# A change to a kernel

A Trainium2 kernel in raw Bass. Each change is traced through the code before it is run; then its result is given, and at the end why.

## The inputs

From the reference program:

~~~python
kernel_name = 'mk_adj_resnorm_d2_adj_r2_64f22c'
_drawn_inputs = setup_inputs
def setup_inputs(seed: int=0):
    np.random.seed(seed)
    _w = jnp.asarray
    def _rec_inputs():
        import jax
        import jax.numpy as jnp
        _gk = jax.random.key(seed)
        x = -0.0005207 + 1.001 * jax.random.normal(jax.random.fold_in(_gk, 1), (8192, 128), jnp.float32)
        _a = jax.random.bernoulli(jax.random.fold_in(_gk, 2), 0.000488281, (8192, 8192))
        _a = jnp.logical_or(_a, jnp.swapaxes(_a, -1, -2))
        _a = jnp.logical_or(_a, jnp.eye(8192, dtype=bool))
        _af = _a.astype(jnp.float32)
        _af = _af * jax.random.uniform(jax.random.fold_in(_gk, 3), (8192, 8192), jnp.float32, 0.05, 1)
        adj = _af
        return (x, adj)
    x, adj = _rec_inputs()
    def _L0_gnn_setup():
        import jax, jax.numpy as jnp
        import numpy as np
        N, F, OUT = (4096, 128, 128)
        key = jax.random.key(seed)
        k1, k2, k3, k4 = jax.random.split(key, 4)
        features = jax.random.normal(k1, (N, F), dtype=jnp.float32)
        adj = jax.random.uniform(k2, (N, N), dtype=jnp.float32)
        gain = float(np.sqrt(2.0))
        b_n = gain * np.sqrt(6.0 / (F + F))
        neigh_W = jax.random.uniform(k3, (F, F), dtype=jnp.float32, minval=-b_n, maxval=b_n)
        b_l = gain * np.sqrt(6.0 / (2 * F + OUT))
        lin_W = jax.random.uniform(k4, (OUT, 2 * F), dtype=jnp.float32, minval=-b_l, maxval=b_l)
        return {'features': features, 'adj': adj, 'neigh_W': neigh_W, 'lin_W': lin_W}
    _L0_gnn_all = _L0_gnn_setup()
    _L0_gnn_in = {k: v for k, v in _L0_gnn_all.items() if k in ('neigh_W', 'lin_W')}
    del _L0_gnn_all
    def _L1_gnn_setup():
        import jax, jax.numpy as jnp
        import numpy as np
        N_NODES = 8192
        D_FEAT = 128
        key = jax.random.key(seed)
        k1, k2, k3, k4 = jax.random.split(key, 4)
        X = jax.random.normal(k1, (N_NODES, D_FEAT), dtype=jnp.float32)
        A_hat = jax.random.uniform(k2, (N_NODES, N_NODES), dtype=jnp.float32) / N_NODES
        w = jax.random.uniform(k3, (N_NODES,), dtype=jnp.float32)
        W_agg = jax.random.normal(k4, (D_FEAT, D_FEAT), dtype=jnp.float32) / np.sqrt(D_FEAT)
        return {'X': X, 'A_hat': A_hat, 'w': w, 'W_agg': W_agg}
    _L1_gnn_all = _L1_gnn_setup()
    _L1_gnn_in = {k: v for k, v in _L1_gnn_all.items() if k in ('w', 'W_agg')}
    del _L1_gnn_all
    return {'x': x, 'adj': adj, 'L0_gnn_neigh_W': _L0_gnn_in['neigh_W'], 'L0_gnn_lin_W': _L0_gnn_in['lin_W'], 'L1_gnn_w': _L1_gnn_in['w'], 'L1_gnn_W_agg': _L1_gnn_in['W_agg']}
def setup_inputs(seed=0):
    import zlib
    import numpy as np
    out = dict(_drawn_inputs(seed))
    spreads = {}
    factors = {}
    for name, (base, spread) in spreads.items():
        noise = np.random.default_rng([zlib.crc32(name.encode()), seed]).standard_normal(out[name].shape)
        drawn = base * np.exp(spread * noise) if base else spread * noise
        out[name] = jnp.asarray(drawn.astype(out[name].dtype))
    for name, factor in factors.items():
        out[name] = (out[name] * factor).astype(out[name].dtype)
    return out
~~~

## The kernel

This version passes the check below. Parts that the changes do not touch are left out, as marked.

~~~python
from contextlib import ExitStack
import concourse.bass as bass
from concourse import mybir
ALU = mybir.AluOpType
ACT = mybir.ActivationFunctionType
F32 = mybir.dt.float32
F32R = mybir.dt.float32r
P = 128
NODES = 8192
FEAT = 128
LAST = FEAT - 1
BLOCK = 512
CHUNKS = NODES // P
BLOCKS = NODES // BLOCK
SUBS = BLOCK // P
TILE_CHUNKS = SUBS
TILES = CHUNKS // TILE_CHUNKS
TILE_COLS = TILE_CHUNKS * BLOCK
RING = 4
LATE_SLOTS = 8
EARLY_SLOTS = 2
HI_BUFS = 2
LO_BUFS = 2
EPS = 1e-5
FIRST_SHARING = 1
FIRST_PARTIAL = 2
MOST_SHARED = 11
HALVES = 2
FINE = 3
HALF_COLS = TILE_COLS // HALVES
HALF_CHUNKS = TILE_CHUNKS // HALVES
BLOCKS_FIRST = 2
WARM = 4, 3
def shared(b):
    return max(0, min(b - 1, MOST_SHARED))
def layer0_tiles(b):
    if b == BLOCKS - 1:
        return list(range(TILES))
    return list(range(shared(b), TILES)) + list(range(shared(b)))
LAYER1_ROWS = [0] + [b for pair in zip(range(BLOCKS - 1, BLOCKS // 2, -1), range(1, BLOCKS // 2)) for b in pair]
LAYER1_ROWS.append(BLOCKS // 2)
ROWS = [(0, b, layer0_tiles(b)) for b in range(BLOCKS)] + [(1, b, list(range(shared(b), TILES))) for b in LAYER1_ROWS]
JOBS = [(r, tile) for r, (_, _, tiles) in enumerate(ROWS) for tile in tiles]
ROW_END = []
for _, _, row_tiles in ROWS:
    ROW_END.append((ROW_END[-1] if ROW_END else 0) + len(row_tiles))
ROW_START = [0] + ROW_END[:-1]
LAST_L0 = BLOCKS - 1
def early_blocks(early):
    last = BLOCKS - (EARLY_SLOTS - 1 - early) * SUBS - 1
    return last - SUBS + 1, last
# ... lines 52 to 58 left out
    for late in range(LATE_SLOTS):
# ... lines 60 to 66 left out
        at, slot = free_at.pop(0)
# ... lines 68 to 71 left out
        elif slot in until:
# ... lines 73 to 82 left out
PLACES = place_tiles()
ACT_STEPS = {
    0: {2: "sums", 3: "partial", 4: "scale", 9: "std", 12: "x1 hi"},
    1: {5: "relu a", 6: "relu b", 10: "std", 11: "norm a", 12: "norm b"},
}
DVE_STEPS = {
    0: {3: "inverse", 5: "y", 6: "stats a", 7: "stats b", 9: "rstd", 10: "norm a", 11: "norm b", 12: "x1 lo"},
    1: {2: "add", 3: "x1", 6: "y", 7: "stats a", 8: "stats b", 9: "vare", 10: "rstd"},
}
PE_STEPS = {0: {1: "turn"}, 1: {2: "turn"}, "moved": {}}
MOVED_ROWS = range(BLOCKS - 1)
SQUARE = 32
SQUARES = P // SQUARE
ACT_STEPS["moved"] = {3: "partial", 13: "scale", 18: "std", 24: "x1 hi"}
DVE_STEPS["moved"] = {2: "squares", 11: "inverse", 14: "y", 15: "stats a", 16: "stats b", 19: "rstd", 20: "norm a",
                      21: "norm b", 26: "x1 lo"}
def kind(r):
    if r == len(ROWS) - 2:
        return "ahead"
    return "moved" if r in MOVED_ROWS else ROWS[r][0]
def turned_before(r):
    return sum(1 for q in range(r) if q not in MOVED_ROWS)
def moved_before(r):
    return sum(1 for q in range(r) if q in MOVED_ROWS)
ACT_STEPS["ahead"] = {5: "relu a", 6: "relu b", 9: "std", 10: "norm a", 11: "norm b"}
DVE_STEPS["ahead"] = {2: "add", 3: "x1", 6: "y", 7: "stats", 8: "vare", 9: "rstd"}
PE_STEPS["ahead"] = {2: "turn"}
TAIL = 13
LAST_ROW = len(ROWS) - 1
LAST_JOB = len(JOBS) - 1
ENDS = 2
END_COLS = BLOCK // ENDS
END_SUBS = SUBS // ENDS
def steps_due(steps, p):
    return [(r, steps[kind(r)][p + 1 - ROW_END[r]]) for r in range(LAST_ROW) if p + 1 - ROW_END[r] in steps[kind(r)]]
def graph_two_layers(nc, adj_tiles, xT, neigh_W, lin_WT, w_nodes, W_agg, partials, out):
    with ExitStack() as ctx:
        def sb(name, shape, dt=F32):
            return ctx.enter_context(nc.sbuf_tensor(name, shape, dt))
        def bank(name):
            return ctx.enter_context(nc.psum_tensor(name, [P, BLOCK], F32))
        def sem(name):
            return ctx.enter_context(nc.semaphore(name))
        ring = sb("ring", [P, RING, TILE_COLS])
        adj_hi = sb("adj_hi", [P, HI_BUFS, TILE_COLS], F32R)
        adj_lo = sb("adj_lo", [P, LO_BUFS, TILE_COLS], F32R)
        with nc.sbuf_tensor("late_ring", [P, LATE_SLOTS, TILE_COLS], F32) as late_ring:
            pass
        h = sb("h", [P, CHUNKS, 2, FEAT], F32R)
        h_hi, h_lo = h[:, :, 0, :], h[:, :, 1, :]
        with nc.sbuf_tensor("residual", [P, CHUNKS, FEAT], F32) as residual_sb:
            pass
        x1_hi = sb("x1_hi", [P, CHUNKS, FEAT], F32R)
        with nc.sbuf_tensor("x_cols", [P, BLOCKS, BLOCK], F32) as x_cols:
            pass
        x1_lo = sb("x1_lo", [P, CHUNKS, FEAT], F32R)
        x1_hi_flat = x1_hi[:, :, :].rearrange("p c f -> p (c f)")
        x1_lo_flat = x1_lo[:, :, :].rearrange("p c f -> p (c f)")
        agg_w = sb("agg_w", [P, FEAT])
        w_sb = sb("w_sb", [P, CHUNKS])
        ident = sb("ident", [P, FEAT])
        gate = sb("gate", [P, CHUNKS])
        keep = sb("keep", [P, CHUNKS])
        eps_kept = sb("eps_kept", [P, CHUNKS])
        with nc.sbuf_tensor("setup", [P, 4, FEAT], F32) as setup:
            pass
        sumT = sb("sumT", [P, BLOCK])
        neigh_w = setup[:, 0, :]
        lin_w = setup[:, 1:3, :]
        lin_shift = setup[:, 3, :]
        stage = sb("stage", [P, SUBS, FEAT])
        with nc.sbuf_tensor("first_w", [P, FEAT], F32) as first_w:
            pass
        partial_in = sb("partial_in", [P, BLOCK])
        part = sb("part", [P, SUBS, FEAT])
        with nc.sbuf_tensor("first_w_split", [P, 2, 2 * FEAT], F32R) as first_w_split:
# ... lines 159 to 165 left out
        stats = sb("stats", [P, SUBS, 3])
        vare = sb("vare", [P, SUBS])
        std = sb("std", [P, SUBS])
        rstd = sb("rstd", [P, SUBS])
        shift = sb("shift", [P, SUBS])
        acc = [bank("acc0"), bank("acc1")]
        turned = bank("turned")
        resid = bank("resid")
        h_ps = ctx.enter_context(nc.psum_tensor("h_ps", [P, 2, TILE_CHUNKS, 2, FEAT], F32))
        acc_partial = [h_ps[:, 1, 2 * n:2 * n + 2, :, :].rearrange("p c w f -> p (c w f)") for n in range(2)]
        moved_v = partial_in[:, :].rearrange("p (s f) -> p s f", s=SUBS)
        stage_flat = stage[:, :, :].rearrange("p s f -> p (s f)")
        part_flat = part[:, :, :].rearrange("p s f -> p (s f)")
        y_flat = [b[:, :, :].rearrange("p s f -> p (s f)") for b in y]
        turned_v = turned[:, :].rearrange("p (s f) -> p s f", s=SUBS)
        end_turned = [turned_v, resid[:, :].rearrange("p (s f) -> p s f", s=SUBS)]
        mean, spread = stats[:, :, 1], stats[:, :, 2]
        weights_in = sem("weights_in")
        agg_w_in = sem("agg_w_in")
        w_in = sem("w_in")
        neigh_in = sem("neigh_in")
# ... lines 187 to 191 left out
        out_done = sem("out_done")
# ... lines 193 to 226 left out
        hi_used = sem("hi_used")
        tile_used = sem("tile_used")
        sum_copied = sem("sum_copied")
        sum_added = sem("sum_added")
        partial_copied = sem("partial_copied")
        turned_made = sem("turned_made")
        squares_made = sem("squares_made")
        squares_moved = sem("squares_moved")
        part_made = sem("part_made")
        deg_made = sem("deg_made")
        inv_made = sem("inv_made")
        residual_made = sem("residual_made")
        y_made = sem("y_made")
        stats_made = sem("stats_made")
        vare_made = sem("vare_made")
        std_made = sem("std_made")
        rstd_made = sem("rstd_made")
        shift_made = sem("shift_made")
        normed_made = sem("normed_made")
        out_made = sem("out_made")
        x1_hi_made = sem("x1_hi_made")
        x1_lo_made = sem("x1_lo_made")
        def raw(slot):
            if slot >= RING + LATE_SLOTS:
                first, last = early_blocks(slot - RING - LATE_SLOTS)
                return x_cols[:, first:last + 1, :].rearrange("p b c -> p (b c)")
            return ring[:, slot, :] if slot < RING else late_ring[:, slot - RING, :]
        def job_of(p):
            r, tile = JOBS[p]
            layer, b, _ = ROWS[r]
            return r, layer, b, tile, layer == 0 and tile < shared(b)
        block = ctx.enter_context(nc.Block())
        @block.sync
        def _(sp):
            sp.dma_start(lin_w[:, :, :], lin_WT).then_inc(weights_in, 16)
            for t in range(BLOCKS_FIRST):
                sp.dma_start(x_cols[:, t, :], xT[:, t * BLOCK:(t + 1) * BLOCK]).then_inc(x_in[t], 16)
            for p in range(len(JOBS)):
                _, layer, b, tile, _ = job_of(p)
                slot, _, free = PLACES[p]
                if free is not None and free[0] == "split":
                    sp.wait_ge(lo_made, free[1])
                elif free is not None and free[0] == "projected":
                    sp.wait_ge(h_summed, free[1])
                elif free is not None:
                    sp.wait_ge(tile_used, free[1])
                if p < FINE:
                    for n in range(HALVES):
                        cols = slice(n * HALF_COLS, (n + 1) * HALF_COLS)
                        sp.dma_start(raw(p)[:, cols], adj_tiles[p, :, cols]).then_inc(first_in[p * HALVES + n], 16)
                else:
                    sp.dma_start(raw(slot), adj_tiles[b * TILES + tile, :, :]).then_inc(tile_in[slot], 16)
                if p + 2 < TILES:
                    t = p + 2
                    sp.dma_start(x_cols[:, t, :], xT[:, t * BLOCK:(t + 1) * BLOCK]).then_inc(x_in[t], 16)
                if p == RING:
                    sp.dma_start(agg_w[:, :], W_agg).then_inc(agg_w_in, 16)
            last = LAYER1_ROWS[-1]
            sp.wait_ge(end_normed, 1)
            sp.dma_start(out[:, last * SUBS + END_SUBS:(last + 1) * SUBS, :],
                         stage[:, END_SUBS:SUBS, :]).then_inc(last_out_done, 16)
            sp.wait_ge(last_out_done, 16 * ENDS)
        @block.gpsimd
        def _(pool):
            nc.gpsimd.memset(ident[:, :], 0.0).then_inc(ident_zero, 1)
            nc.gpsimd.memset(eps[:, :], EPS).then_inc(eps_made, 1)
            nc.gpsimd.memset(part[:, :, LAST:FEAT], 0.0).then_inc(zero_made, 1)
            nc.gpsimd.memset(h_hi[:, :, LAST:FEAT].bitcast(F32), 1.0)
            nc.gpsimd.memset(h_lo[:, :, LAST:FEAT].bitcast(F32), 0.0).then_inc(ones_made, 1)
            pool.wait_ge(ident_zero, 1)
            nc.gpsimd.affine_select(out=ident[:, :], in_=ident[:, :], compare_op=ALU.not_equal, fill=1.0, base=0,
                                    pattern=[[-1, FEAT]], channel_multiplier=1).then_inc(ident_made, 1)
            for r in range(BLOCKS):
                if r in MOVED_ROWS:
                    pool.wait_ge(squares_made, moved_before(r + 1))
                    if r:
                        pool.wait_ge(part_made, r)
                    squares = sumT[:, :].rearrange("p (s n) -> p s n", s=SUBS)
                    for feats in range(SQUARES):
                        fr = slice(feats * SQUARE, (feats + 1) * SQUARE)
                        for some in range(SQUARES):
                            nr = slice(some * SQUARE, (some + 1) * SQUARE)
                            done = nc.gpsimd.tensor_copy(moved_v[nr, :, fr], squares[fr, :, nr])
                    done.then_inc(squares_moved, 1)
                if r >= FIRST_PARTIAL:
                    n = r - FIRST_PARTIAL
                    pool.wait_ge(partial_copied, n + 1)
                    pool.dma_start(partials[n, :, :], stage_flat).then_inc(partial_stored, 16)
            pool.wait_ge(partial_stored, 16 * (BLOCKS - FIRST_PARTIAL))
            for i, b in enumerate(LAYER1_ROWS):
                if shared(b):
                    pool.wait_ge(sum_added, i)
                    pool.wait_ge(part_made, BLOCKS)
                    pool.dma_start(partial_in[:, :], partials[b - FIRST_PARTIAL, :, :]).then_inc(partial_loaded, 16)
                if i:
                    before = LAYER1_ROWS[i - 1]
                    pool.wait_ge(out_made, i)
                    pool.dma_start(out[:, before * SUBS:(before + 1) * SUBS, :], stage[:, :, :]).then_inc(out_done, 16)
            pool.wait_ge(out_done, 16 * (BLOCKS - 1))
        @block.scalar
        def _(act):
            act.dma_start(neigh_w[:, :], neigh_W).then_inc(neigh_in, 16)
            act.dma_start(w_sb[:, :], w_nodes).then_inc(w_in, 16)
            nc.scalar.preload_act_table(ACT.Sigmoid)
            def input_hi(t):
                act.wait_ge(x_in[t], 16)
                nc.scalar.copy(x1_hi_flat[:, t * BLOCK:(t + 1) * BLOCK], x_cols[:, t, :]).then_inc(x_hi_made, 1)
            def project_hi(t):
                act.wait_ge(h_summed, t + 1)
                chunks = slice(t * TILE_CHUNKS, (t + 1) * TILE_CHUNKS)
                nc.scalar.copy(h_hi[:, chunks, 0:LAST], h_ps[:, t % 2, :, 0, 0:LAST]).then_inc(h_hi_made, 1)
            def residual(t):
                act.wait_ge(h_lo_made, t + 1)
                nc.scalar.copy(residual_sb[:, t * TILE_CHUNKS:(t + 1) * TILE_CHUNKS, :],
                               h_ps[:, t % 2, :, 1, :]).then_inc(resid_made, 1)
            def finish(r, step):
                layer, b, _ = ROWS[r]
                i = r - BLOCKS
                if step == "sums":
                    act.wait_ge(tile_used, ROW_END[r])
                    if turned_before(r):
                        act.wait_ge(turned_made, turned_before(r))
                    if r - 1 in MOVED_ROWS:
                        act.wait_ge(squares_moved, moved_before(r))
                    nc.scalar.copy(sumT[:, :], acc[r % 2][:, :]).then_inc(sum_copied, 1)
                elif step == "partial" and shared(b):
                    act.wait_ge(tile_used, ROW_END[r])
                    if b > FIRST_PARTIAL:
                        act.wait_ge(partial_stored, 16 * (b - FIRST_PARTIAL))
                    nc.scalar.copy(stage_flat, acc_partial[b % 2]).then_inc(partial_copied, 1)
                elif step == "scale":
                    act.wait_ge(inv_made, b + 1)
                    if r:
                        act.wait_ge(y_made, r)
                    for s in range(SUBS):
                        sums = moved_v if r in MOVED_ROWS else turned_v
                        done = nc.scalar.activation(part[:, s, 0:LAST], sums[:, s, 0:LAST], ACT.Copy,
                                                    scale=inv_deg[:, s:s + 1])
                    done.then_inc(part_made, 1)
                elif step in ("relu a", "relu b"):
                    act.wait_ge(turned_made, turned_before(r + 1))
                    act.wait_ge(y_made, r)
                    for s in (0, 1) if step == "relu a" else (2, 3):
                        done = nc.scalar.activation(part[:, s, :], turned_v[:, s, :], ACT.Relu,
                                                    scale=gate[:, b * SUBS + s:b * SUBS + s + 1])
                    if step == "relu b":
                        done.then_inc(part_made, 1)
                elif step == "std" and layer == 0:
                    act.wait_ge(eps_made, 1)
                    act.wait_ge(stats_made, r + 1)
                    nc.scalar.activation(std[:, :], spread, ACT.Sqrt, bias=eps[:, :], scale=1.0 / FEAT).then_inc(std_made, 1)
                elif step == "std":
                    act.wait_ge(vare_made, i + 1)
                    nc.scalar.activation(std[:, :], vare[:, :], ACT.Sqrt).then_inc(std_made, 1)
                elif step == "x1 hi":
                    act.wait_ge(normed_made, b + 1)
                    nc.scalar.copy(x1_hi[:, b * SUBS:(b + 1) * SUBS, :], y[r % 2][:, :, :]).then_inc(x1_hi_made, 1)
                elif step in ("norm a", "norm b"):
                    act.wait_ge(shift_made, i + 1)
                    if i == 0:
                        act.wait_ge(partial_stored, 16 * (BLOCKS - FIRST_PARTIAL))
                    else:
                        act.wait_ge(out_done, 16 * i)
                    for s in (0, 1) if step == "norm a" else (2, 3):
                        done = nc.scalar.activation(stage[:, s, :], y[r % 2][:, s, :], ACT.Identity,
                                                    bias=shift[:, s:s + 1], scale=rstd[:, s:s + 1])
                    if step == "norm b":
                        done.then_inc(out_made, 1)
            def first_cast(p, n):
                act.wait_ge(first_in[p * HALVES + n], 16)
                cols = slice(n * HALF_COLS, (n + 1) * HALF_COLS)
                return nc.scalar.copy(adj_hi[:, p % HI_BUFS, cols], raw(p)[:, cols])
            act.wait_ge(m_made, 1)
            nc.scalar.copy(first_w_hi[:, FEAT:2 * FEAT], first_w[:, :]).then_inc(m_hi_made, 1)
            input_hi(0)
            act.wait_ge(g_summed, 1)
            nc.scalar.copy(first_w_hi[:, 0:FEAT], turned[:, 0:FEAT]).then_inc(first_w_hi_made, 1)
            act.wait_ge(w_in, 16)
            nc.scalar.activation(gate[:, :], w_sb[:, :], ACT.Sigmoid).then_inc(gate_made, 1)
# ... lines 406 to 409 left out
            residual(0)
            input_hi(2)
            for p in range(1, len(JOBS) + TAIL):
                if p < len(JOBS):
                    slot, loads, _ = PLACES[p]
                    if 0 < p < TILES:
                        project_hi(p)
                    if p == ROW_END[0] + 6:
                        nc.scalar.preload_act_table(ACT.Sqrt)
                    if p >= HI_BUFS:
                        act.wait_ge(hi_used, p - HI_BUFS + 1)
                        act.wait_ge(lo_made, p - HI_BUFS + 1)
                    if p < FINE:
                        first_cast(p, 0).then_inc(first_hi_made, 1)
                        first_cast(p, 1).then_inc(hi_made, 1)
                    else:
                        act.wait_ge(tile_in[slot], 16 * loads)
                        nc.scalar.copy(adj_hi[:, p % HI_BUFS, :], raw(slot)).then_inc(hi_made, 1)
                    if p < TILES - 2:
                        residual(p)
# ... lines 430 to 439 left out
            for e in range(ENDS):
# ... lines 441 to 446 left out
                done.then_inc(half_relu, 1)
            act.wait_ge(vare_made, BLOCKS)
            nc.scalar.activation(std[:, :], vare[:, :], ACT.Sqrt).then_inc(std_made, 1)
            act.wait_ge(out_done, 16 * (BLOCKS - 1))
            act.wait_ge(shift_made, BLOCKS)
            for s in range(END_SUBS):
                done = nc.scalar.activation(stage[:, s, :], ybuf[:, s, :], ACT.Identity, bias=shift[:, s:s + 1],
                                            scale=rstd[:, s:s + 1])
            done.then_inc(half_normed, 1)
            act.wait_ge(half_normed, 1)
            act.dma_start(out[:, last * SUBS:last * SUBS + END_SUBS, :], stage[:, 0:END_SUBS, :]).then_inc(last_out_done, 16)
        @block.vector
        def _(dve):
            dve.wait_ge(weights_in, 16)
            nc.vector.tensor_scalar(lin_shift, lin_w[:, 1, :], lin_w[:, 1, LAST:FEAT], None, ALU.subtract).then_inc(lin_shifted, 1)
            dve.wait_ge(ident_made, 1)
            nc.vector.tensor_tensor(first_w[:, :], lin_w[:, 0, :], ident[:, :], ALU.add).then_inc(m_made, 1)
            dve.wait_ge(m_hi_made, 1)
            nc.vector.tensor_tensor(first_w_lo[:, FEAT:2 * FEAT], first_w[:, :], first_w_hi[:, FEAT:2 * FEAT].bitcast(F32),
                                    ALU.subtract)
            def gates():
                dve.wait_ge(gate_made, 1)
                nc.vector.tensor_scalar(keep[:, :], gate[:, :], -1.0, 2.0, ALU.mult, ALU.add).then_inc(kept_made, 1)
                dve.wait_ge(kept_made, 1)
                nc.vector.reciprocal(keep[:, :], keep[:, :]).then_inc(inv_kept_made, 1)
                dve.wait_ge(inv_kept_made, 1)
                nc.vector.tensor_tensor(gate[:, :], gate[:, :], keep[:, :], ALU.mult).then_inc(gate_scaled, 1)
                nc.vector.scalar_tensor_tensor(out=eps_kept[:, :], in0=keep[:, :], scalar=EPS, in1=keep[:, :],
                                               op0=ALU.mult, op1=ALU.mult)
            def input_lo(t):
                dve.wait_ge(x_hi_made, t + 1)
                nc.vector.tensor_tensor(x1_lo_flat[:, t * BLOCK:(t + 1) * BLOCK], x_cols[:, t, :],
                                        x1_hi_flat[:, t * BLOCK:(t + 1) * BLOCK].bitcast(F32), ALU.subtract).then_inc(x_lo_made, 1)
            def project_lo(t):
                dve.wait_ge(h_hi_made, t + 1)
                chunks = slice(t * TILE_CHUNKS, (t + 1) * TILE_CHUNKS)
                nc.vector.tensor_tensor(h_lo[:, chunks, 0:LAST], h_ps[:, t % 2, :, 0, 0:LAST],
                                        h_hi[:, chunks, 0:LAST].bitcast(F32), ALU.subtract).then_inc(h_lo_made, 1)
            def finish(r, step):
                layer, b, _ = ROWS[r]
                i = r - BLOCKS
                nodes = slice(b * SUBS, (b + 1) * SUBS)
                if step == "squares":
                    dve.wait_ge(tile_used, ROW_END[r])
                    if turned_before(r):
                        dve.wait_ge(turned_made, turned_before(r))
                    if moved_before(r):
                        dve.wait_ge(squares_moved, moved_before(r))
                    nc.vector.transpose(sumT[:, :], acc[r % 2][:, :]).then_inc(squares_made, 1)
                elif step == "inverse":
                    if r in MOVED_ROWS:
                        dve.wait_ge(squares_moved, moved_before(r + 1))
                    else:
                        dve.wait_ge(turned_made, turned_before(r + 1))
                    if r:
                        dve.wait_ge(part_made, r)
                    nc.vector.tensor_scalar(deg1[:, :], (moved_v if r in MOVED_ROWS else turned_v)[:, :, LAST], 1.0, None, ALU.add).then_inc(deg_made, 1)
                    dve.wait_ge(deg_made, b + 1)
                    nc.vector.reciprocal(inv_deg[:, :], deg1[:, :]).then_inc(inv_made, 1)
                elif step == "add":
                    dve.wait_ge(tile_used, ROW_END[r])
                    dve.wait_ge(turned_made, turned_before(r))
                    if shared(b):
                        dve.wait_ge(partial_loaded, 16 * sum(1 for c in LAYER1_ROWS[:i + 1] if shared(c)))
                        nc.vector.tensor_tensor(sumT[:, :], acc[r % 2][:, :], partial_in[:, :], ALU.add).then_inc(sum_added, 1)
                    else:
                        nc.vector.tensor_copy(sumT[:, :], acc[r % 2][:, :]).then_inc(sum_added, 1)
                elif step == "x1":
                    dve.wait_ge(x1_lo_made, b + 1)
                    if i >= 2:
                        dve.wait_ge(out_made, i - 1)
                    nc.vector.tensor_tensor(y[r % 2][:, :, :], x1_hi[:, nodes, :].bitcast(F32),
                                            x1_lo[:, nodes, :].bitcast(F32), ALU.add).then_inc(residual_made, 1)
                elif step == "y":
                    dve.wait_ge(part_made, r + 1)
                    if layer == 0:
                        dve.wait_ge(zero_made, 1)
                        dve.wait_ge(resid_made, b + 1)
                        nc.vector.tensor_tensor(y[r % 2][:, :, :], residual_sb[:, nodes, :], part[:, :, :],
                                                ALU.add).then_inc(y_made, 1)
                    else:
                        dve.wait_ge(residual_made, i + 1)
                        nc.vector.tensor_tensor(y_flat[r % 2], y_flat[r % 2], part_flat, ALU.add).then_inc(y_made, 1)
                elif step in ("stats", "stats a", "stats b"):
                    dve.wait_ge(y_made, r + 1)
# ... lines 532 to 536 left out
                elif step == "vare":
                    dve.wait_ge(stats_made, r + 1)
                    nc.vector.scalar_tensor_tensor(out=vare[:, :], in0=spread, scalar=1.0 / FEAT, in1=eps_kept[:, nodes],
                                                   op0=ALU.mult, op1=ALU.add).then_inc(vare_made, 1)
                elif step == "rstd":
                    dve.wait_ge(std_made, r + 1)
                    nc.vector.reciprocal(rstd[:, :], std[:, :]).then_inc(rstd_made, 1)
                    if layer:
                        dve.wait_ge(rstd_made, r + 1)
# ... lines 546 to 558 left out
            def first_split(p, n):
                cols = slice(n * HALF_COLS, (n + 1) * HALF_COLS)
                return nc.vector.tensor_tensor(adj_lo[:, p % LO_BUFS, cols], raw(p)[:, cols],
                                               adj_hi[:, p % HI_BUFS, cols].bitcast(F32), ALU.subtract)
# ... lines 563 to 596 left out
            ybuf = y[LAST_ROW % 2]
            dve.wait_ge(turned_made, turned_before(LAST_ROW))
            dve.wait_ge(partial_loaded, 16 * sum(1 for c in LAYER1_ROWS if shared(c)))
            dve.wait_ge(tile_used, LAST_JOB)
            nc.vector.tensor_tensor(sumT[:, :], acc[LAST_ROW % 2][:, :], partial_in[:, :], ALU.add).then_inc(sum_added, 1)
            dve.wait_ge(sum_added, BLOCKS)
            for e in range(ENDS):
                cols = slice(e * END_COLS, (e + 1) * END_COLS)
                dve.wait_ge(half_summed, e + 1)
                nc.vector.tensor_tensor(sumT[:, cols], sumT[:, cols], acc_partial[e][:, cols], ALU.add).then_inc(half_added, 1)
                if e == 0:
                    dve.wait_ge(x1_lo_made, last + 1)
                    dve.wait_ge(out_made, BLOCKS - 2)
                    nc.vector.tensor_tensor(ybuf[:, :, :], x1_hi[:, nodes, :].bitcast(F32),
                                            x1_lo[:, nodes, :].bitcast(F32), ALU.add).then_inc(residual_made, 1)
            dve.wait_ge(residual_made, BLOCKS)
            for e in range(ENDS):
                subs = slice(e * END_SUBS, (e + 1) * END_SUBS)
                dve.wait_ge(half_relu, e + 1)
                nc.vector.tensor_tensor(ybuf[:, subs, :], ybuf[:, subs, :], part[:, subs, :], ALU.add).then_inc(half_y, 1)
                dve.wait_ge(half_y, e + 1)
                nc.vector.bn_stats(stats[:, subs, :].rearrange("p s k -> p (s k)"),
                                   ybuf[:, subs, :].rearrange("p s f -> p f s")).then_inc(half_stats, 1)
            dve.wait_ge(half_stats, ENDS)
            nc.vector.scalar_tensor_tensor(out=vare[:, :], in0=spread, scalar=1.0 / FEAT, in1=eps_kept[:, nodes],
                                           op0=ALU.mult, op1=ALU.add).then_inc(vare_made, 1)
            dve.wait_ge(std_made, LAST_ROW + 1)
            nc.vector.reciprocal(rstd[:, :], std[:, :]).then_inc(rstd_made, 1)
            dve.wait_ge(rstd_made, LAST_ROW + 1)
            nc.vector.scalar_tensor_tensor(out=shift[:, :], in0=mean, scalar=-1.0, in1=rstd[:, :],
                                           op0=ALU.mult, op1=ALU.mult).then_inc(shift_made, 1)
            dve.wait_ge(out_done, 16 * (BLOCKS - 1))
            for s in range(END_SUBS, SUBS):
                done = nc.vector.tensor_scalar(stage[:, s, :], ybuf[:, s, :], stats[:, s, 1:2], rstd[:, s:s + 1],
# ... lines 631 to 633 left out
        def _(pe):
            def warm(count):
                for _ in range(count):
                    nc.tensor.matmul(resid[:, 0:FEAT], ident[:, :], ident[:, :], start=True, stop=True)
# ... lines 638 to 640 left out
            pe.wait_ge(neigh_in, 16)
            nc.tensor.matmul(turned[:, 0:FEAT], neigh_w[:, :], lin_shift, start=True, stop=True).then_inc(g_summed, 1)
            warm(WARM[1])
            pe.wait_ge(first_w_hi_made, 1)
            def project(t):
                if t >= 2:
                    pe.wait_ge(resid_made, t - 1)
                    pe.wait_ge(h_lo_made, t - 1)
                pe.wait_ge(x_hi_made, t + 1)
                for s in range(TILE_CHUNKS):
                    at = t * BLOCK + s * P
                    for n, (stay, move) in enumerate(((x1_hi_flat, first_w_hi), (x1_lo_flat, first_w_hi), (x1_hi_flat, first_w_lo))):
                        if s == 0 and n == 1:
                            pe.wait_ge(x_lo_made, t + 1)
                        if t == 0 and s == 0 and n == 2:
                            pe.wait_ge(first_w_lo_made, 1)
                        done = nc.tensor.matmul(h_ps[:, t % 2, s, :, :].rearrange("p w f -> p (w f)"), stay[:, at:at + P],
                                                move, start=(n == 0), stop=(n == 2))
                done.then_inc(h_summed, 1)
            def turn(r):
                layer, b, _ = ROWS[r]
                if r:
                    pe.wait_ge(y_made, r)
                if layer == 0:
                    pe.wait_ge(ident_made, 1)
                    pe.wait_ge(sum_copied, turned_before(b + 1))
                    for s in range(SUBS):
                        done = nc.tensor.transpose(turned_v[:, s, :], sumT[:, s * P:(s + 1) * P], ident[:, :])
                else:
                    pe.wait_ge(agg_w_in, 16)
                    pe.wait_ge(sum_added, r - BLOCKS + 1)
                    for s in range(SUBS):
                        done = nc.tensor.matmul(turned_v[:, s, :], sumT[:, s * P:(s + 1) * P], agg_w[:, :],
                                                start=True, stop=True)
                done.then_inc(turned_made, 1)
            project(0)
            project(1)
            pe.wait_ge(ones_made, 1)
            for p in range(FINE):
                chunk = p * TILE_CHUNKS
                pe.wait_ge(h_hi_made, p + 1)
                for half in range(HALVES):
                    if half == 0:
                        pe.wait_ge(first_hi_made, p + 1)
                    else:
# ... lines 686 to 702 left out
            for p in range(FINE, len(JOBS) + TAIL):
                if p < len(JOBS):
                    r, layer, b, tile, sharing = job_of(p)
                    chunk = tile * TILE_CHUNKS
                    if p == ROW_START[r] and r >= 2:
                        if r - 2 in MOVED_ROWS:
                            pe.wait_ge(squares_made, moved_before(r - 1))
                        elif r - 2 < BLOCKS:
                            pe.wait_ge(sum_copied, turned_before(r - 1))
                        else:
                            pe.wait_ge(sum_added, r - 2 - BLOCKS + 1)
                    feats = [(acc[r % 2], *((x1_hi, x1_lo) if layer else (h_hi, h_lo)), p == ROW_START[r],
                              p == min(ROW_END[r], LAST_JOB) - 1)]
# ... lines 716 to 727 left out
                    if p == LAST_JOB:
                        pe.wait_ge(partial_copied, BLOCKS - FIRST_PARTIAL)
                        for e in range(ENDS):
                            for n, (stay, move) in enumerate(((x1_hi, adj_hi), (x1_lo, adj_hi), (x1_hi, adj_lo))):
# ... lines 732 to 748 left out
                    for bank_, feat_hi, _, _, last in feats:
                        for k in range(TILE_CHUNKS):
                            done = nc.tensor.matmul(bank_[:, :], feat_hi[:, chunk + k, :],
                                                    adj_lo[:, p % LO_BUFS, k * BLOCK:(k + 1) * BLOCK], start=False,
                                                    stop=(last and k == TILE_CHUNKS - 1))
                    done.then_inc(tile_used, 1)
                    if 2 <= p + 2 < TILES:
                        project(p + 2)
                for r, step in steps_due(PE_STEPS, p):
                    turn(r)
            pe.wait_ge(y_made, LAST_ROW)
            for e in range(ENDS):
                pe.wait_ge(half_added, e + 1)
                for s in range(e * END_SUBS, (e + 1) * END_SUBS):
                    done = nc.tensor.matmul(end_turned[e][:, s, :], sumT[:, s * P:(s + 1) * P], agg_w[:, :],
                                            start=True, stop=True)
                done.then_inc(half_turned, 1)
def kernel(x, adj, L0_gnn_neigh_W, L0_gnn_lin_W, L1_gnn_w, L1_gnn_W_agg):
    import numpy as np
# ... lines 768 to 780 left out
    args = [nc.dram_tensor(name, a.shape, mybir.dt.from_np(a.dtype), kind="ExternalInput").ap()
            for name, a in arrays.items()]
    partials = nc.dram_tensor("partials", (BLOCKS - FIRST_SHARING, P, BLOCK), F32).ap()
    out = nc.dram_tensor("out", (P, CHUNKS, FEAT), F32, kind="ExternalOutput").ap()
# ... lines 785 to 788 left out
~~~

## The check

Each version is built for the chip and then run in the instruction-level simulator with its race detector on. The run must end, and the outputs must be finite and agree with the reference within bounds. A version can fail by a data race, a semaphore race, a deadlock, NaN or inf, wrong values, a read of memory that it has not written, or a refusal by the build. The simulator fills memory that was never written with NaN and refuses most reads of bytes that still belong to an earlier tile.

## Change 1, to the kernel above

~~~diff
--- before.py
+++ after.py
@@ -17,7 +17,7 @@
 TILES = CHUNKS // TILE_CHUNKS
 TILE_COLS = TILE_CHUNKS * BLOCK
 RING = 4
-LATE_SLOTS = 8
+LATE_SLOTS = 7
 EARLY_SLOTS = 2
 HI_BUFS = 2
 LO_BUFS = 2
@@ -90,6 +90,24 @@
     1: {2: "add", 3: "x1", 6: "y", 7: "stats a", 8: "stats b", 9: "vare", 10: "rstd"},
 }
 PE_STEPS = {0: {1: "turn"}, 1: {2: "turn"}, "moved": {}}
+WEIGHED_ROWS = range(BLOCKS, BLOCKS + 12)
+LATER_ROW = WEIGHED_ROWS[-1] + 1
+for r in WEIGHED_ROWS:
+    ends = 0 if (r - BLOCKS) % 2 == 0 else len(ROWS[r][2])
+    at = 0 if ends == 0 else 11
+    squares = 5 if ends == 0 else 14 - ends
+    x1 = 6 if ends == 0 else 22 - ends
+    relu = 14 - ends + at
+    ACT_STEPS["weighed", ends] = {3: "sums hi", relu - 1: "relu a", relu: "relu b", relu + 5: "std", relu + 6: "norm a", relu + 7: "norm b"}
+    DVE_STEPS["weighed", ends] = {2: "add", 3: "sums lo", squares: "squares", x1: "x1", relu + 1: "y", relu + 2: "stats a",
+                                  relu + 3: "stats b", relu + 4: "vare", relu + 5: "rstd"}
+    PE_STEPS["weighed", ends] = {4: "weigh"}
+ACT_STEPS["later"] = {8: "relu a", 9: "relu b", 17: "std", 18: "norm a", 19: "norm b"}
+DVE_STEPS["later"] = {2: "add", 6: "x1", 9: "y", 14: "stats a", 15: "stats b", 16: "vare", 17: "rstd"}
+PE_STEPS["later"] = {2: "turn"}
+ACT_STEPS["less late"] = {8: "relu a", 9: "relu b", 13: "std", 14: "norm a", 15: "norm b"}
+DVE_STEPS["less late"] = {2: "add", 8: "x1", 9: "y", 10: "stats a", 11: "stats b", 12: "vare", 13: "rstd"}
+PE_STEPS["less late"] = {2: "turn"}
 MOVED_ROWS = range(BLOCKS - 1)
 SQUARE = 32
 SQUARES = P // SQUARE
@@ -99,11 +117,17 @@
 def kind(r):
     if r == len(ROWS) - 2:
         return "ahead"
+    if r == LATER_ROW:
+        return "later"
+    if r == LATER_ROW + 1:
+        return "less late"
+    if r in WEIGHED_ROWS:
+        return "weighed", 0 if (r - BLOCKS) % 2 == 0 else len(ROWS[r][2])
     return "moved" if r in MOVED_ROWS else ROWS[r][0]
 def turned_before(r):
-    return sum(1 for q in range(r) if q not in MOVED_ROWS)
+    return sum(1 for q in range(r) if q not in MOVED_ROWS and q not in WEIGHED_ROWS)
 def moved_before(r):
-    return sum(1 for q in range(r) if q in MOVED_ROWS)
+    return sum(1 for q in range(r) if q in MOVED_ROWS or q in WEIGHED_ROWS)
 ACT_STEPS["ahead"] = {5: "relu a", 6: "relu b", 9: "std", 10: "norm a", 11: "norm b"}
 DVE_STEPS["ahead"] = {2: "add", 3: "x1", 6: "y", 7: "stats", 8: "vare", 9: "rstd"}
 PE_STEPS["ahead"] = {2: "turn"}
@@ -126,7 +150,9 @@
         ring = sb("ring", [P, RING, TILE_COLS])
         adj_hi = sb("adj_hi", [P, HI_BUFS, TILE_COLS], F32R)
         adj_lo = sb("adj_lo", [P, LO_BUFS, TILE_COLS], F32R)
-        with nc.sbuf_tensor("late_ring", [P, LATE_SLOTS, TILE_COLS], F32) as late_ring:
+        with nc.sbuf_tensor("late_ring", [P, LATE_SLOTS + 1, TILE_COLS], F32) as late_ring:
+            pass
+        with nc.sbuf_tensor("weighed", [P, LATE_SLOTS + 1, 4, BLOCK], F32R) as weighed:
             pass
         h = sb("h", [P, CHUNKS, 2, FEAT], F32R)
         h_hi, h_lo = h[:, :, 0, :], h[:, :, 1, :]
@@ -139,6 +165,8 @@
         x1_hi_flat = x1_hi[:, :, :].rearrange("p c f -> p (c f)")
         x1_lo_flat = x1_lo[:, :, :].rearrange("p c f -> p (c f)")
         agg_w = sb("agg_w", [P, FEAT])
+        agg_hi = sb("agg_hi", [P, FEAT], F32R)
+        agg_lo = sb("agg_lo", [P, FEAT], F32R)
         w_sb = sb("w_sb", [P, CHUNKS])
         ident = sb("ident", [P, FEAT])
         gate = sb("gate", [P, CHUNKS])
@@ -174,6 +202,9 @@
         h_ps = ctx.enter_context(nc.psum_tensor("h_ps", [P, 2, TILE_CHUNKS, 2, FEAT], F32))
         acc_partial = [h_ps[:, 1, 2 * n:2 * n + 2, :, :].rearrange("p c w f -> p (c w f)") for n in range(2)]
         moved_v = partial_in[:, :].rearrange("p (s f) -> p s f", s=SUBS)
+        sums_hi, sums_lo = weighed[:, LATE_SLOTS, 0, :], weighed[:, LATE_SLOTS, 1, :]
+        product_squares = late_ring[:, LATE_SLOTS, 2 * BLOCK:3 * BLOCK]
+        product_v = late_ring[:, LATE_SLOTS, 3 * BLOCK:4 * BLOCK].rearrange("p (s f) -> p s f", s=SUBS)
         stage_flat = stage[:, :, :].rearrange("p s f -> p (s f)")
         part_flat = part[:, :, :].rearrange("p s f -> p (s f)")
         y_flat = [b[:, :, :].rearrange("p s f -> p (s f)") for b in y]
@@ -233,6 +264,11 @@
         squares_made = sem("squares_made")
         squares_moved = sem("squares_moved")
         part_made = sem("part_made")
+        agg_hi_made = sem("agg_hi_made")
+        agg_lo_made = sem("agg_lo_made")
+        sums_hi_made = sem("sums_hi_made")
+        sums_lo_made = sem("sums_lo_made")
+        product_made = sem("product_made")
         deg_made = sem("deg_made")
         inv_made = sem("inv_made")
         residual_made = sem("residual_made")
@@ -318,10 +354,24 @@
                     pool.wait_ge(sum_added, i)
                     pool.wait_ge(part_made, BLOCKS)
                     pool.dma_start(partial_in[:, :], partials[b - FIRST_PARTIAL, :, :]).then_inc(partial_loaded, 16)
-                if i:
-                    before = LAYER1_ROWS[i - 1]
-                    pool.wait_ge(out_made, i)
+                r = BLOCKS + i - 1
+                if r in WEIGHED_ROWS:
+                    pool.wait_ge(squares_made, moved_before(r + 1))
+                    pool.wait_ge(part_made, r)
+                    squares = product_squares.rearrange("p (s n) -> p s n", s=SUBS)
+                    for feats in range(SQUARES):
+                        fr = slice(feats * SQUARE, (feats + 1) * SQUARE)
+                        for some in range(SQUARES):
+                            nr = slice(some * SQUARE, (some + 1) * SQUARE)
+                            done = nc.gpsimd.tensor_copy(product_v[nr, :, fr], squares[fr, :, nr])
+                    done.then_inc(squares_moved, 1)
+                if i >= 2:
+                    before = LAYER1_ROWS[i - 2]
+                    pool.wait_ge(out_made, i - 1)
                     pool.dma_start(out[:, before * SUBS:(before + 1) * SUBS, :], stage[:, :, :]).then_inc(out_done, 16)
+            before = LAYER1_ROWS[BLOCKS - 2]
+            pool.wait_ge(out_made, BLOCKS - 1)
+            pool.dma_start(out[:, before * SUBS:(before + 1) * SUBS, :], stage[:, :, :]).then_inc(out_done, 16)
             pool.wait_ge(out_done, 16 * (BLOCKS - 1))
         @block.scalar
         def _(act):
@@ -349,6 +399,11 @@
                     if r - 1 in MOVED_ROWS:
                         act.wait_ge(squares_moved, moved_before(r))
                     nc.scalar.copy(sumT[:, :], acc[r % 2][:, :]).then_inc(sum_copied, 1)
+                elif step == "sums hi":
+                    act.wait_ge(sum_added, i + 1)
+                    if i:
+                        act.wait_ge(product_made, i)
+                    nc.scalar.copy(sums_hi, sumT[:, :]).then_inc(sums_hi_made, 1)
                 elif step == "partial" and shared(b):
                     act.wait_ge(tile_used, ROW_END[r])
                     if b > FIRST_PARTIAL:
@@ -364,10 +419,14 @@
                                                     scale=inv_deg[:, s:s + 1])
                     done.then_inc(part_made, 1)
                 elif step in ("relu a", "relu b"):
-                    act.wait_ge(turned_made, turned_before(r + 1))
+                    if r in WEIGHED_ROWS:
+                        act.wait_ge(squares_moved, moved_before(r + 1))
+                    else:
+                        act.wait_ge(turned_made, turned_before(r + 1))
                     act.wait_ge(y_made, r)
+                    sums = product_v if r in WEIGHED_ROWS else turned_v
                     for s in (0, 1) if step == "relu a" else (2, 3):
-                        done = nc.scalar.activation(part[:, s, :], turned_v[:, s, :], ACT.Relu,
+                        done = nc.scalar.activation(part[:, s, :], sums[:, s, :], ACT.Relu,
                                                     scale=gate[:, b * SUBS + s:b * SUBS + s + 1])
                     if step == "relu b":
                         done.then_inc(part_made, 1)
@@ -416,6 +475,9 @@
                         project_hi(p)
                     if p == ROW_END[0] + 6:
                         nc.scalar.preload_act_table(ACT.Sqrt)
+                    if p == ROW_END[7]:
+                        act.wait_ge(agg_w_in, 16)
+                        nc.scalar.copy(agg_hi[:, :], agg_w[:, :]).then_inc(agg_hi_made, 1)
                     if p >= HI_BUFS:
                         act.wait_ge(hi_used, p - HI_BUFS + 1)
                         act.wait_ge(lo_made, p - HI_BUFS + 1)
@@ -473,6 +535,8 @@
                 nc.vector.tensor_tensor(gate[:, :], gate[:, :], keep[:, :], ALU.mult).then_inc(gate_scaled, 1)
                 nc.vector.scalar_tensor_tensor(out=eps_kept[:, :], in0=keep[:, :], scalar=EPS, in1=keep[:, :],
                                                op0=ALU.mult, op1=ALU.mult)
+                dve.wait_ge(agg_hi_made, 1)
+                nc.vector.tensor_tensor(agg_lo[:, :], agg_w[:, :], agg_hi[:, :].bitcast(F32), ALU.subtract).then_inc(agg_lo_made, 1)
             def input_lo(t):
                 dve.wait_ge(x_hi_made, t + 1)
                 nc.vector.tensor_tensor(x1_lo_flat[:, t * BLOCK:(t + 1) * BLOCK], x_cols[:, t, :],
@@ -486,7 +550,15 @@
                 layer, b, _ = ROWS[r]
                 i = r - BLOCKS
                 nodes = slice(b * SUBS, (b + 1) * SUBS)
-                if step == "squares":
+                if step == "squares" and layer:
+                    dve.wait_ge(product_made, i + 1)
+                    if i:
+                        dve.wait_ge(squares_moved, moved_before(r))
+                    nc.vector.transpose(product_squares, turned[:, :]).then_inc(squares_made, 1)
+                elif step == "sums lo":
+                    dve.wait_ge(sums_hi_made, i + 1)
+                    nc.vector.tensor_tensor(sums_lo, sumT[:, :], sums_hi.bitcast(F32), ALU.subtract).then_inc(sums_lo_made, 1)
+                elif step == "squares":
                     dve.wait_ge(tile_used, ROW_END[r])
                     if turned_before(r):
                         dve.wait_ge(turned_made, turned_before(r))
@@ -659,7 +731,9 @@
                 done.then_inc(h_summed, 1)
             def turn(r):
                 layer, b, _ = ROWS[r]
-                if r:
+                if r - 1 in WEIGHED_ROWS:
+                    pe.wait_ge(squares_made, moved_before(r))
+                elif r:
                     pe.wait_ge(y_made, r)
                 if layer == 0:
                     pe.wait_ge(ident_made, 1)
@@ -673,6 +747,18 @@
                         done = nc.tensor.matmul(turned_v[:, s, :], sumT[:, s * P:(s + 1) * P], agg_w[:, :],
                                                 start=True, stop=True)
                 done.then_inc(turned_made, 1)
+            def weigh(r):
+                i = r - BLOCKS
+                pe.wait_ge(agg_hi_made, 1)
+                pe.wait_ge(agg_lo_made, 1)
+                pe.wait_ge(part_made, BLOCKS)
+                if i:
+                    pe.wait_ge(squares_made, moved_before(r))
+                pe.wait_ge(sums_hi_made, i + 1)
+                nc.tensor.matmul(turned[:, :], agg_hi[:, :], sums_hi, start=True, stop=False)
+                nc.tensor.matmul(turned[:, :], agg_lo[:, :], sums_hi, start=False, stop=False)
+                pe.wait_ge(sums_lo_made, i + 1)
+                nc.tensor.matmul(turned[:, :], agg_hi[:, :], sums_lo, start=False, stop=True).then_inc(product_made, 1)
             project(0)
             project(1)
             pe.wait_ge(ones_made, 1)
@@ -755,7 +841,10 @@
                     if 2 <= p + 2 < TILES:
                         project(p + 2)
                 for r, step in steps_due(PE_STEPS, p):
-                    turn(r)
+                    if step == "weigh":
+                        weigh(r)
+                    else:
+                        turn(r)
             pe.wait_ge(y_made, LAST_ROW)
             for e in range(ENDS):
                 pe.wait_ge(half_added, e + 1)
~~~

### Trace

1. Hunks in order.
 - `LATE_SLOTS` 8→7: the slots in `place_tiles`, and `raw`'s threshold.
 - Step tables: weighed rows 16..27, "later" 28, "less late" 29; `kind`, `turned_before` and `moved_before` follow.
 - Buffers: `late_ring` gets 8 slots in name, a `weighed` alias, `agg_hi`, `agg_lo`, and views `sums_hi`, `sums_lo`, `product_squares`, `product_v` in slot 7.
 - Five semaphores.
 - Pool: squares are moved for weighed rows, and output stores run one row later.
 - Act: "sums hi", relu from `product_v`, `agg_hi` at `p == ROW_END[7]`.
 - DVE: `agg_lo` in `gates`, "sums lo", layer-1 "squares".
 - PE: `weigh`, and a changed wait in `turn`.

2. Space, in bytes per partition. ring 32768, adj 32768, h 65536, x1_hi and x1_lo 65536: 196608. The three agg tensors add 1536, w_sb 256, ident 512, gate/keep/eps_kept 768: 199680. sumT, stage, partial_in and part add 8192: 207872. Two y buffers of 2048: 211968, with `first_w_split` released like the other `with` tensors. Small tensors, even padded to 32, add about 288: 212256. The limit is about 212,800. It fits by about 550 bytes, with y's declaration left out.

3. What lies under slot 7? `late_ring`, `weighed` and `h` start at one address. Eight slots of 8192 are 65536, exactly h. Slot 7 is h chunks 56..63. Do adjacency tiles still land there? `raw` sends slots 4..10 to late slots 0..6 and 11, 12 to the early views, so no. The loop over `LATE_SLOTS` in `place_tiles` is printed; its rest is left out.

4. Is h dead at the first write? Row 16's "sums hi" waits `sum_added` 1. The add waits `tile_used` at ROW_END[16], after every layer-0 matmul. The Pool memsets of h precede PE through `ones_made`. Closed.

5. New operands. `sums_hi` and `sums_lo` are written through the F32R name `weighed` and read by matmuls through it. `product_squares` and `product_v` are written and read as F32. PE reads SBUF and writes one 512-column bank, `turned`; DVE reads PSUM; Pool touches only SBUF. Flags are start on the first matmul and stop on the third. Legal.

6. Values. `agg_hi`ᵀ·`sums_hi` gives [feature out, node], where the old product gave [node, feature]. DVE transposes 32×32 blocks (the Trainium skill's Vector engine page limits its transpose to these), and Pool places `squares[fr, :, nr]` at `product_v[nr, :, fr]`, for all 16 pairs. That completes the transpose, column `LAST` included. Only the lo·lo term is dropped. Closed.

7. Row ends, counted from row 16's end: i=0..15 give 0,5,21,26,41,46,60,65,78,84,96,103,114,122,132,141. Tables: ends=0 has squares 5, x1 6, relu 13/14, y 15, rstd 19, norm 20/21. ends=5 has squares 9, x1 17, relu 19/20, y 21, rstd 25, norm 26/27. ends=6 has 8, 16, 18/19, 20, 24, 25/26. ends=7 has 7, 15, 17/18, 19, 23, 24/25.

8. Are counted steps in row order? x1 at 6,22,27,43,47,63,66,82,84,100,102,118,120,130,135: rising. y at 15,26,36,47,56,67,75,86,93,104,111,122,123,131,138: rising. norm b at 21,32,42,53,62,73,81,92,99,110,117,128,133,137,143: rising. So the counts name the right rows. At 123 row 12's y and row 11's stats use different y buffers.

9. y reuse: x1 waits `out_made` i−1. Row 2 x1 at 27 against norm 21; row 8 at 84 against 81; row 13 at 130 against 128; row 14 at 135 against 133. No circular wait.

10. Single stats/std/rstd/shift. Row 11: rstd at 126, norm 127/128. Row 12: stats 128/129, vare 130, rstd 131. Row 11's shift has already read stats on DVE. Row 12's rstd waits `std_made`, which Act issues after row 11's norm; ScalarE is strict FIFO. Closed, and the other rows have wider gaps.

11. `sumT`: "sums lo" on DVE waited `sums_hi_made`, and PE's `weigh` waits `sums_lo_made` ahead of the tile whose `tile_used` the next add waits for, so both readers are past. Row 28's `turn` reads it; row 29's add waits `turned_made` turned_before(29)=2. Closed.

12. `sums_hi` reuse: Act waits `product_made` i. "sums lo" waits `sums_hi_made` i+1, so it follows too. The third matmul carries the increment and MATMULs complete in order.

13. `turned`: row 16's weigh waits `part_made` 16, past row 15's scale. Next weighs wait `squares_made` moved_before(r), 16 for row 17. Row 28's turn waits 27, the transpose of row 27. Rows 29 and 30 wait y_made. No bank conflict remains.

14. `product_squares`: the transpose for i≥1 waits `squares_moved` for earlier rows. `product_v`: Pool waits `part_made` r, so row r−1's relu has read it. Act waits `squares_moved` moved_before(r+1). Each relu reads a complete move.

15. Can Pool's later stores deadlock? Iteration i: load row i, move row i−1, store row i−2. Iteration 1: load needs add 0 at 2; move needs squares at 5. Iteration 3: load needs add 2 (23), used at 28; move 2 needs squares 26 and relu 1 at 25; store 1 needs norm 32. Iteration 7: after store 4 (62), load 7 used at 67; move 6 needs 65 and 66, used at 73. Iteration 11: load used at 105 after store 8 (99); move 10 needs 103, used at 109. Iteration 13: load used at 124 after store 10 (117). Iteration 14: load used at 134 after store 11 (128). Iteration 15: store 13 needs norm 137, and the last store needs 143. Norm i needs store i−1, in iteration i+1 behind the move of row i, always before its relu. No cycle.

16. Could an output store race `stage`? Norm i waits `out_done` 16·i with exactly i stores issued, and each store waits its row's `out_made`. The final row waits 240. Closed.

17. Setup of agg: Act waits `agg_w_in`, DVE waits `agg_hi_made`, PE waits both. The call of `gates()` is in left-out lines. Called well before ROW_END[7] it would hang against `lo_made`; the printed lines do not decide that.

18. Weighing: no printed access lacks an order. The riskiest new access is Pool's write of `product_v` over data that relu reads, closed by `pool.wait_ge(part_made, r)`. The remaining risk is the unseen place of `gates()`, then slot placement. The forecast is a pass.

Verdict before the run: it passes the check (chance of passing: 80 in 100).

### Result

The version passed the check. It also gave the right result on a Trainium2 chip.

## Why change 1 passed

A near version deadlocked:

~~~text
DeadlockException: Deadlock detected!
simulate(): machine quiescent with 7 timeline(s) still parked — deadlock:
  Core 0: ACT waits for DVE, DVE waits for PL, PL waits for ACT.
  Core 0: ACT is stuck at I-3665 (Activation, kernel.py:439): vare_made (Sem195) is 11 and must be >= 12. DVE I-5789 (TensorScalarPtr, kernel.py:611) would add 1, but comes 3 instructions after I-5784, where DVE is stuck; 4 more instructions would add to it.
  Core 0: DVE is stuck at I-5784 (TensorTensor, kernel.py:583): partial_loaded (Sem140) is 176 and must be >= 192. PL I-1482 (DMACopy, kernel.py:351) would add 16, but comes 2 instructions after I-1479, where PL is stuck; 2 more instructions would add to it.
[cut]
~~~

From that version to this one:

~~~diff
--- before.py
+++ after.py
@@ -103,7 +103,10 @@
                                   relu + 3: "stats b", relu + 4: "vare", relu + 5: "rstd"}
     PE_STEPS["weighed", ends] = {4: "weigh"}
-ACT_STEPS["later"] = {11: "relu a", 12: "relu b", 17: "std", 18: "norm a", 19: "norm b"}
-DVE_STEPS["later"] = {2: "add", 3: "x1", 12: "y", 14: "stats a", 15: "stats b", 16: "vare", 17: "rstd"}
+ACT_STEPS["later"] = {8: "relu a", 9: "relu b", 17: "std", 18: "norm a", 19: "norm b"}
+DVE_STEPS["later"] = {2: "add", 6: "x1", 9: "y", 14: "stats a", 15: "stats b", 16: "vare", 17: "rstd"}
 PE_STEPS["later"] = {2: "turn"}
+ACT_STEPS["less late"] = {8: "relu a", 9: "relu b", 13: "std", 14: "norm a", 15: "norm b"}
+DVE_STEPS["less late"] = {2: "add", 8: "x1", 9: "y", 10: "stats a", 11: "stats b", 12: "vare", 13: "rstd"}
+PE_STEPS["less late"] = {2: "turn"}
 MOVED_ROWS = range(BLOCKS - 1)
 SQUARE = 32
@@ -117,4 +120,6 @@
     if r == LATER_ROW:
         return "later"
+    if r == LATER_ROW + 1:
+        return "less late"
     if r in WEIGHED_ROWS:
         return "weighed", 0 if (r - BLOCKS) % 2 == 0 else len(ROWS[r][2])
@@ -361,16 +366,11 @@
                             done = nc.gpsimd.tensor_copy(product_v[nr, :, fr], squares[fr, :, nr])
                     done.then_inc(squares_moved, 1)
-                    if i >= 2:
-                        before = LAYER1_ROWS[i - 2]
-                        pool.wait_ge(out_made, i - 1)
-                        pool.dma_start(out[:, before * SUBS:(before + 1) * SUBS, :], stage[:, :, :]).then_inc(out_done, 16)
-                    if r == WEIGHED_ROWS[-1]:
-                        pool.wait_ge(out_made, i)
-                        pool.dma_start(out[:, LAYER1_ROWS[i - 1] * SUBS:(LAYER1_ROWS[i - 1] + 1) * SUBS, :],
-                                       stage[:, :, :]).then_inc(out_done, 16)
-                elif i:
-                    before = LAYER1_ROWS[i - 1]
-                    pool.wait_ge(out_made, i)
+                if i >= 2:
+                    before = LAYER1_ROWS[i - 2]
+                    pool.wait_ge(out_made, i - 1)
                     pool.dma_start(out[:, before * SUBS:(before + 1) * SUBS, :], stage[:, :, :]).then_inc(out_done, 16)
+            before = LAYER1_ROWS[BLOCKS - 2]
+            pool.wait_ge(out_made, BLOCKS - 1)
+            pool.dma_start(out[:, before * SUBS:(before + 1) * SUBS, :], stage[:, :, :]).then_inc(out_done, 16)
             pool.wait_ge(out_done, 16 * (BLOCKS - 1))
         @block.scalar
~~~

The place that decides is Pool's queue near row 27. Pool issues `partial_in` loads and `out` stores in one order, so a store must not wait for a norm on ACT whose `vare` DVE issues only after the add that uses the next load. The new `if i >= 2:` with `pool.wait_ge(out_made, i - 1)` keeps this.

In iteration 12 it waits for 11, row 26's norm, at 117 from row 16's end. The load for row 29 follows, and DVE needs it at 124.

The near version added `if r == WEIGHED_ROWS[-1]:` with `pool.wait_ge(out_made, i)`, which waits for 12, row 27's norm at 128. That norm needs `vare_made` 12, which DVE issues at 125, after row 29's add at 124. The add waits for `partial_loaded` 192, the twelfth load (`i` = 13), behind the Pool wait. ACT at `vare_made` 11 and DVE at 176 match. The message does not print Pool's semaphore; `out_made` is likely.

The table hunks close a second cycle (not run): with type 1 steps, row 29's x1 would wait at 125 for `out_made` 12, while row 27's rstd stands at 126 on DVE. "less late" puts x1 at 130.

The rule comes from code and message: each queue stops at its first unmet wait.

The trace in hindsight. The forecast was right. Step 15 decided it: "load used at 124 after store 10 (117)" is the exact margin that the near version lost; steps 8 and 9 closed the x1 cycle with 130 against 128.

Step 10 is false in "the other rows have wider gaps". From row 11's norm b (128) to row 12's rstd (131) is 3; from row 12's norm b (133) to row 13's rstd (135) is only 2. Its safety stands: row 13's rstd waits for `std_made`, issued on Act after that norm.

Step 17 rested on the unseen call of `gates()`, step 3 on the left-out part of `place_tiles`, and step 2 on y's unseen declaration. The result settles all three for this version.

To carry over. When output stores and input loads share one issuing queue and steps are delayed, compare for each iteration the step that satisfies the store's wait with the step that uses the next load. Do the same for each in-order DVE wait on `out_made`.
